# A change to a kernel

A Trainium2 kernel in raw Bass. Each change is traced through the code before it is run; then its result is given, and at the end why.

## The inputs

From the reference program:

~~~python
kernel_name = 'mk_gnn_ffn_d1_gnn_r8_961ee9'
~~~

The reference program's inputs, by name, type and shape:

~~~text
x: float32 [6250, 768]
src: int32 [100000]
dst: int32 [100000]
L0_gnn_W1: float32 [768, 768]
L0_gnn_b1: float32 [768]
L0_gnn_W2: float32 [768, 768]
L0_gnn_b2: float32 [768]
L0_ffn_phi: float32 [768, 32, 32]
L0_ffn_scale: float32 [1]
L0_ffn_w1: float32 [32, 768, 384]
L0_ffn_b1: float32 [32, 384]
L0_ffn_w2: float32 [32, 384, 768]
L0_ffn_b2: float32 [32, 768]
~~~

## The kernel

This version passes the check below. Parts that the changes do not touch are left out, as marked.

~~~python
from contextlib import ExitStack
import concourse.bass as bass
from concourse import mybir
F32 = mybir.dt.float32
F16 = mybir.dt.float16
I32 = mybir.dt.int32
ALU = mybir.AluOpType
ACT = mybir.ActivationFunctionType
AX_X = mybir.AxisListType.X
P = 128
N = 6250
D = 768
E = 100000
DC = D // P
NBR = (N + P - 1) // P
# ... lines 16 to 20 left out
CT = 17
CW = 18
NT = NBR * CT
ACCS = 4
# ... lines 25 to 30 left out
NS = 32
K = NX * NS
H = 384
HC = H // P
# ... lines 35 to 45 left out
def wait(eng, sem, value):
    if isinstance(value, int) and value <= 0:
        return
    eng.wait_ge(sem, value)
# ... lines 50 to 65 left out
class Chain:
    def __init__(self, eng, sem):
        self.eng, self.sem, self.n, self.base = eng, sem, 0, 0
    def at(self, base):
# ... lines 70 to 74 left out
def gnn_ffn(nc, x, src, dst, W1, b1, W2, b2, phi, scale, w1, eb1, w2, eb2, out):
# ... lines 76 to 84 left out
    with ExitStack() as top:
        def sb(name, shape, dt):
            return top.enter_context(nc.sbuf_tensor(name, shape, dt))
# ... lines 88 to 92 left out
        tab = sb("tab", [1, 4 * NBR], I32)
# ... lines 94 to 114 left out
        with ExitStack() as mid:
# ... lines 116 to 119 left out
            with ExitStack() as conv:
                def sbc(name, shape, dt):
                    return conv.enter_context(nc.sbuf_tensor(name, shape, dt))
                Ws = sbc("Ws", [P, 4 * DC * D], F16)
                brow1 = sbc("brow1", [P, D], F32)
                inv1 = sbc("inv1", [P, 1], F32)
                out2 = sbc("out2", [P, 1], F32)
# ... lines 127 to 132 left out
def prepare(nc, x, src, dst, src_pad, dst_pad, tab_dram, x_pad, acc, dloc, idx, tab, dinv, dinv_as,
            lnf, lnb, valid, ident16, iota_x, table1, W1, W2, w_in):
    with ExitStack() as ctx:
# ... lines 136 to 139 left out
        def sb(name, shape, dt):
            return ctx.enter_context(nc.sbuf_tensor(name, shape, dt))
        def ps(name, shape, dt):
            return ctx.enter_context(nc.psum_tensor(name, shape, dt))
        TR = 6
        WB = DC * K // D
# ... lines 146 to 151 left out
        ident32 = sb("ident32", [P, P], F32)
# ... lines 153 to 163 left out
        stage = arena[:, :].rearrange("p (s d) -> p s d", s=TR)
        ones16 = sb("ones16", [P, P], F16)
        zeros16 = sb("zeros16", [P, P], F16)
# ... lines 167 to 178 left out
        tiles = sb("tiles", [P, NBR], F32)
# ... lines 180 to 198 left out
        t_b = sb("t_b", [P, NBR], F32)
# ... lines 200 to 223 left out
        psC = ps("psC", [P, 512], F32)
# ... lines 225 to 239 left out
        rooted = sem("rooted")
# ... lines 241 to 268 left out
        with nc.Block() as block:
            @block.sync
            def _(sp):
# ... lines 272 to 297 left out
                for b in range(NBR):
# ... lines 299 to 301 left out
                    at = b - (WB + DC - 1)
                    if at >= 0 and at % 2 == 0 and at // 2 < 2 * DC:
                        half, c = divmod(at // 2, DC)
# ... lines 305 to 326 left out
            def _(act):
                for b in range(NBR):
# ... lines 329 to 331 left out
                    nc.scalar.activation(unused[:, b % 2, :], acc[:, b, :], ACT.Copy, accum_out=total[:, b:b + 1]).then_inc(totals, 1)
                act.wait_ge(totals, NBR)
                nc.scalar.activation(nmean[:, :], total[:, :], ACT.Copy, scale=-1.0 / D).then_inc(means, 1)
# ... lines 335 to 340 left out
                nc.scalar.activation(dinv[:, 0:NBR], deg[:, 0:NBR], ACT.Sqrt).then_inc(rooted, 1)
                act.wait_ge(var_ready, 1)
                nc.scalar.activation(rstd[:, :], rstd[:, :], ACT.Sqrt).then_inc(std_ready, 1)
                def normalise(b):
                    if b < NBR and by_scalar(b):
                        nc.scalar.activation(acc[:, b, :], acc[:, b, :], ACT.Identity, bias=lnb[:, b:b + 1], scale=lnf[:, b:b + 1]).then_inc(y_ready, 1)
# ... lines 347 to 350 left out
                for b in range(NBR):
# ... lines 352 to 356 left out
                    nc.scalar.activation(stage[:, b % TR, 0:D], acc[:, b, :], ACT.Copy).then_inc(row_hi, 1)
                    normalise(b + AHEAD)
            @block.tensor
            def _(pe):
                pe.wait_ge(consts, 5)
                pe.wait_ge(dst_f, 1)
                for q in range(QC):
                    mm = nc.tensor.transpose(psT[:, q * P:(q + 1) * P], work[:, q, :], ident32[:, :])
                mm.then_inc(dst_t, 1)
                nc.tensor.matmul(psD[:, 0:NBR], ident16[:, :], ones16[:, 0:NBR], start=True, stop=False, skip_group_check=True)
                def count(i):
                    for s in range(2):
# ... lines 369 to 371 left out
                        for t in range(HT):
                            mm = nc.tensor.matmul(psD[:, 0:NBR], oh_lo[:, s, :, t], oh_hi[:, s, :, t], start=False, stop=False, skip_group_check=True)
                        mm.then_inc(oh_used, 1)
                rounds(pe, nround, count)
                nc.tensor.matmul(psD[:, 0:NBR], zeros16[:, :], ones16[:, 0:NBR], start=False, stop=True, skip_group_check=True).then_inc(deg_done, 1)
                pe.wait_ge(deg_read, 2)
                nc.tensor.matmul(psC[:, 0:NBR], ones32[:, :], cnt[:, :], start=True, stop=True).then_inc(cnt_sum, 1)
# ... lines 379 to 381 left out
                for q in range(QC):
                    nc.tensor.transpose(psT[:, q * P:(q + 1) * P], work2[:, q, :], ident32[:, :])
                    mm = nc.tensor.transpose(psU[:, q * P:(q + 1) * P], work[:, q, :], ident32[:, :])
                mm.then_inc(tiles_t, 1)
            @block.vector
            def _(v):
# ... lines 388 to 392 left out
                v.memset(zeros16[:, :], 0.0).then_inc(consts, 1)
                v.memset(ones32[:, :], 1.0).then_inc(consts, 1)
                v.memset(ones_b[:, :], 1.0)
                v.memset(dloc[:, NT:NT + CW - CT], -1.0)
                v.memset(tab_i[:, :, 3:4], 0)
                v.wait_ge(iotas, 6)
                v.tensor_copy(iota_x[:, :, :], iota_j[:, :].unsqueeze(2).to_broadcast([P, P, CW])).then_inc(codes, 1)
                v.tensor_scalar(ident16[:, :], diff[:, :], 0.0, None, ALU.is_equal).then_inc(consts, 1)
                v.tensor_scalar(ident32[:, :], diff[:, :], 0.0, None, ALU.is_equal).then_inc(consts, 1)
# ... lines 402 to 414 left out
                def hot_nodes(i):
                    for s in range(2):
                        c = 2 * i + s
                        wait(v, oh_used, c - 1)
                        v.tensor_tensor(
                            oh_lo[:, s], iota_x[:, :, 0:HT],
                            lo16[:, bass.ds(c * HT, HT)].unsqueeze(1).to_broadcast([P, P, HT]), ALU.is_equal).then_inc(lo_ready, 1)
                        v.tensor_tensor(
                            oh_hi[:, s], iota_x[:, 0:NBR, 0:HT],
                            hi16[:, bass.ds(c * HT, HT)].unsqueeze(1).to_broadcast([P, NBR, HT]), ALU.is_equal).then_inc(hi_ready, 1)
# ... lines 425 to 430 left out
                link(v.tensor_tensor_scan(cum[:, :], ones_b[:, :], psC[:, 0:NBR], 0.0, ALU.mult, ALU.add))
                link(v.tensor_tensor(lead[:, :], cum[:, :], psC[:, 0:NBR], ALU.subtract))
                link(v.tensor_copy(int_b[:, :], lead[:, :]))
                link(v.tensor_scalar(int_b[:, :], int_b[:, :], 7, None, ALU.arith_shift_right))
                link(v.tensor_copy(ft[:, :], int_b[:, :]))
                link(v.tensor_scalar(cum[:, :], cum[:, :], -1.0, None, ALU.add))
                link(v.tensor_copy(int_b[:, :], cum[:, :]))
# ... lines 438 to 445 stand in the diff
                link(v.scalar_tensor_tensor(lack[:, :], over[:, :], -1.0, small[:, :], ALU.mult, ALU.mult))
                link(v.tensor_tensor(over[:, :], over[:, :], big[:, :], ALU.mult))
                for to, of in ((lack_s, lack), (over_s, over), (small_s, small), (big_s, big)):
                    link(v.tensor_tensor_scan(to[:, :], ones_b[:, :], of[:, :], 0.0, ALU.mult, ALU.add))
                link(v.tensor_tensor(lack_x[:, :], lack_s[:, :], lack[:, :], ALU.subtract))
                v.wait_ge(sq_ready, NBR)
                v.tensor_scalar(rstd[:, :], squares[:, :], 1.0 / D, EPS_LN, ALU.mult, ALU.add).then_inc(var_ready, 1)
                v.wait_ge(rooted, 1)
# ... lines 454 to 461 left out
                for q, row in enumerate((lack_x, over_s)):
                    v.tensor_tensor(pos_b[:, q, :], row[:, :], ident32[:, 0:NBR], ALU.mult).then_inc(placed, 1)
                link(v.scalar_tensor_tensor(t_b[:, :], small[:, :], FAR, over_s[:, :], ALU.mult, ALU.add))
                v.wait_ge(placed, 2)
                link(v.tensor_reduce(pos_of[:, :], pos_b, AX_X, ALU.add))
                link(v.tensor_scalar(cmp_b[:, 0, :], t_b[:, :], pos_of[:, 0:1], None, ALU.is_le))
                link(v.scalar_tensor_tensor(t_b[:, :], big[:, :], FAR, lack_x[:, :], ALU.mult, ALU.add))
                link(v.tensor_scalar(cmp_b[:, 1, :], t_b[:, :], pos_of[:, 1:2], None, ALU.is_lt))
# ... lines 470 to 472 left out
                for q in range(3):
                    v.tensor_scalar(diag_b[:, q, :], ident32[:, 0:NBR], found_b[:, q:q + 1], None, ALU.mult).then_inc(diag_r, 1)
# ... lines 475 to 482 left out
                link(v.scalar_tensor_tensor(own_b[:, :], own_b[:, :], float(CT), big[:, :], ALU.add, ALU.mult))
                link(v.tensor_tensor(t_b[:, :], tiles[:, :], small[:, :], ALU.mult))
                link(v.tensor_tensor(own_b[:, :], own_b[:, :], t_b[:, :], ALU.add))
                link(v.tensor_tensor(gave[:, :], tiles[:, :], own_b[:, :], ALU.subtract))
                link(v.tensor_tensor_scan(gave_s[:, :], ones_b[:, :], gave[:, :], 0.0, ALU.mult, ALU.add))
                link(v.tensor_tensor(gave_x[:, :], gave_s[:, :], gave[:, :], ALU.subtract))
                link(v.tensor_scalar(t_b[:, :], big_s[:, :], -1.0, None, ALU.add))
                link(v.tensor_copy(int_b[:, :], t_b[:, :]))
# ... lines 491 to 497 left out
                link(v.tensor_tensor(t_b[:, :], ft[:, :], gave[:, :], ALU.add))
                link(v.scalar_tensor_tensor(code_own[:, :], t_b[:, :], 8192.0, code_own[:, :], ALU.mult, ALU.add))
# ... lines 500 to 566 left out
                def low_halves(first, last):
                    for b in range(first, last):
# ... lines 569 to 574 left out
                        v.tensor_tensor(stage[:, b % TR, D:2 * D], acc[:, b, :], stage[:, b % TR, 0:D], ALU.subtract).then_inc(row_lo, 1)
# ... lines 576 to 613 left out
def own_sum(eng, tab, i):
    w = eng.value_load(tab[0:1, 4 * i + 1:4 * i + 2], min_val=0, max_val=255)
    return eng.snap(w >> 6).with_bounds(min_val=0, max_val=ACCS - 1)
def donor_sum(eng, tab, i):
    return eng.value_load(tab[0:1, 4 * i + 2:4 * i + 3], min_val=0, max_val=ACCS - 1)
def pieces(mem, sizes):
    at = 0
    for n in sizes:
        yield mem[:, at:at + n]
        at += n
def first_layer(nc, table, table2, w_in, b1, b2, phi, scale, Ws, brow, brow2, inv, out2, idx, dloc, tab, dinv, dinv_as, dinv_s2,
                dinv_g, phi_h, phi_l, scl, phi_f, phi_mem, ident16, iota_x, rows_mem, sums_mem, misc_mem):
    with ExitStack() as ctx:
        sems = phase_semaphores(nc, ctx)
# ... lines 628 to 630 left out
        def sb(name, shape, dt):
            return ctx.enter_context(nc.sbuf_tensor("a_" + name, shape, dt))
        acc, own, pick, tmp, v2, h2 = pieces(sums_mem, (ACCS * D, 2 * D, P * CW, D, D, D))
        acc = acc.rearrange("p (a d) -> p a d", a=ACCS)
        own = own.bitcast(F16).rearrange("p (s d) -> p s d", s=2)
        pick = pick.bitcast(F16).rearrange("p (s n t) -> p s n t", s=2, t=CW)
        v2 = v2.bitcast(F16).rearrange("p (h d) -> p h d", h=2)
        h2 = h2.bitcast(F16).rearrange("p (h d) -> p h d", h=2)
        ring = rows_mem[:, :].rearrange("p (t d) -> p t d", t=CT)
        W1s = tuple(p.rearrange("p (c d) -> p c d", c=DC) for p in pieces(Ws, (DC * D, DC * D)))
        W2s = tuple(p.rearrange("p (c d) -> p c d", c=DC) for p in pieces(Ws[:, 2 * DC * D:], (DC * D, DC * D)))
        Wf1 = phi_f[:, :, :].rearrange("p c k -> p (c k)")[:, 0:DC * D]
        Wf2 = phi_mem[:, 0:2 * DC * D].bitcast(F32)
        sqw = Ws[:, 2 * DC * D:].bitcast(F32)
        norm, sq0, sq1 = pieces(phi_mem[:, :].bitcast(F32), (K, K, K))
        sq = (sq0, sq1)
        SQ_AT = 4
        NORM_AT = SQ_AT + DC + 2
        RECIP_AT = NORM_AT + 1
# ... lines 650 to 653 left out
        zeros = sb("zeros", [P, 1], F32)
        ones32 = sb("ones32", [P, P], F32)
        f1 = sb("f1", [P, 1], F32)
        ident32 = sb("ident32", [P, P], F32)
# ... lines 658 to 660 left out
        mx = sb("mx", [P, 2], F32)
# ... lines 662 to 666 left out
        sc1 = sb("sc1", [P, 1], F32)
        sc2 = sb("sc2", [P, 1], F32)
        sh = sb("sh", [P, 1], F32)
        st = sb("st", [P, 1], F32)
        invh = sb("invh", [P, 1], F32)
        invt = sb("invt", [P, 1], F32)
        base = sb("base", [P, D], F32)
# ... lines 674 to 682 stand in the diff
        (cleared, picked, consumed, based, owned, evicted, zeroed, wiped, v_hi, v_lo, v_turned, vt_hi, vt_lo, prod1, biased, h_hi, h_f, h_lo, h_turned,
         ht_hi, ht_lo, prod2, t_hi, t_lo) = (sem(n) for n in (
             "cleared", "picked", "consumed", "based", "owned", "evicted", "zeroed", "wiped", "v_hi", "v_lo", "v_turned", "vt_hi", "vt_lo", "prod1", "biased",
             "h_hi", "h_f", "h_lo", "h_turned", "ht_hi", "ht_lo", "prod2", "t_hi", "t_lo"))
        w1_in, w2_in = w_in
        (b_in, p_in, ones, f1_r, bsq_r, sq2_r, col_part, f1_sum, col_sum, maxed, allmax, scaled, hi1, hi2, lo1, lo2,
         bound_r, bound_s, out_r, sqp_r, sqp_sum, normed, rooted, unit, hip, lop, f1_read, mx_turned, top_r, dve) = (sem(n) for n in (
             "b_in", "p_in", "ones", "f1_r", "bsq_r", "sq2_r", "col_part", "f1_sum", "col_sum", "maxed", "allmax", "scaled",
             "hi1", "hi2", "lo1", "lo2", "bound_r", "bound_s", "out_r", "sqp_r", "sqp_sum", "normed", "rooted", "unit", "hip", "lop", "f1_read", "mx_turned", "top_r", "dve"))
        ps_s = ps_t[:, :, :].rearrange("p h n -> p (h n)").bitcast(F32)
        def flat(ap):
            return ap[:, :, :].rearrange("p c n -> p (c n)")
        def acc_rows(a):
            return acc[:, bass.ds(a, 1), :].rearrange("p o d -> p (o d)")
        with nc.Block() as block:
            @block.sync
            def _(sp):
                for i in range(NBR + 3):
                    if i < NBR:
                        b = own_block(sp, tab, i)
                        wait(sp, based, 2 * (i - 1))
                        sp.dma_start(own[:, i % 2, :], table[bass.ds(b * P, P), :]).then_inc(self_in[i % 2], 16)
                    if i == 0:
                        sp.dma_start(brow[:, :], b1.rearrange("(o d) -> o d", o=1).to_broadcast([P, D])).then_inc(b_in, 16)
                    if i == SQ_AT - 1:
                        sp.wait_ge(lo1, 1)
                        sp.dma_start(phi_f[:, :, :], phi.rearrange("(c p) e s -> p c (e s)", p=P)).then_inc(p_in, 16)
                        sp.dma_start(scl[:, :], scale.rearrange("(o d) -> o d", o=1).to_broadcast([P, 1])).then_inc(p_in, 16)
                        sp.dma_start(brow2[:, :], b2.rearrange("(o d) -> o d", o=1).to_broadcast([P, D])).then_inc(p_in, 16)
                    j = i - 3
                    if j >= 0:
                        b = own_block(sp, tab, j)
                        sp.wait_ge(t_hi, j + 1)
                        sp.wait_ge(t_lo, j + 1)
                        sp.dma_start(table2[bass.ds(b * P, P), :], stage[:, j % 2, :]).then_inc(stored[j % 2], 16)
                sp.wait_ge(stored[0], 16 * ((NBR + 1) // 2))
                sp.wait_ge(stored[1], 16 * (NBR // 2))
            @block.gpsimd
            def _(pool):
                for k in range(NT):
                    t = k % CT
                    wait(pool, consumed, k - CT + 1)
                    pool.indirect_dma_start(out=ring[:, t, :], out_offset=None, in_=table,
# ... lines 726 to 734 stand in the diff
                        if c == 0:
                            act.wait_ge(p_in, 48)
                            act.wait_ge(lo2, 1)
                        wait(act, sqp_sum, c - 2)
                        nc.scalar.activation(norm if c == 0 else sq[c % 2], phi_f[:, c, :], ACT.Square).then_inc(sqp_r, 1)
                    c = i - HIGH_AT
                    if 0 <= c < DC:
# ... lines 742 to 748 stand in the diff
                nc.scalar.activation(u[:, :], brow[:, :], ACT.Square, accum_out=bsq[:, :]).then_inc(bsq_r, 1)
                act.wait_ge(w2_in, 16 * DC)
                act.wait_ge(f1_r, 1)
# ... lines 752 to 765 stand in the diff
                        if i == 0:
                            act.wait_ge(col_part, 1)
                            nc.scalar.activation(flat(W2s[0]), Wf2, ACT.Copy, scale=sc2[:, 0:1]).then_inc(hi2, 1)
                            act.wait_ge(bound_r, 1)
                            nc.scalar.activation(top2[:, :], top2[:, :], ACT.Sqrt).then_inc(bound_s, 1)
                    j = i - 1
                    if j >= 0:
                        act.wait_ge(prod2, j + 1)
# ... lines 774 to 780 stand in the diff
                    if i < NBR:
# ... lines 782 to 787 stand in the diff
                        nc.scalar.activation(h2[:, 0, :], u[:, :], ACT.Relu, scale=dinv_s2[:, bass.ds(b, 1)]).then_inc(h_hi, 1)
                        act.wait_ge(h_turned, i + 1)
                        act.wait_ge(prod1, i + 1)
                        nc.scalar.activation(vT[:, 0, :], ps_t[:, 0, 0:D], ACT.Copy).then_inc(ht_hi, 1)
            @block.vector
            def _(v):
                def choose(i):
                    v.tensor_tensor(pick[:, i % 2], iota_x[:, :, :],
                                    dloc[:, i * CT:i * CT + CW].unsqueeze(1).to_broadcast([P, P, CW]), ALU.is_equal).then_inc(picked, 1)
                link = Chain(v, dve)
                def weight_maxima():
                    v.wait_ge(w1_in, 16 * DC)
                    v.tensor_reduce(mx[:, 0:1], Wf1, AX_X, ALU.max, apply_absolute_value=True).then_inc(maxed, 1)
                    v.wait_ge(w2_in, 16 * DC)
                    v.tensor_reduce(mx[:, 1:2], Wf2, AX_X, ALU.max, apply_absolute_value=True).then_inc(maxed, 1)
                def weight_scales():
                    v.wait_ge(b_in, 16)
                    link(v.tensor_reduce(bm[:, :], brow[:, :], AX_X, ALU.max, apply_absolute_value=True))
                    v.wait_ge(mx_turned, 1)
                    link(v.tensor_reduce(top[:, :], ps_o[0:2, 0:P], AX_X, ALU.max))
                    v.tensor_scalar(top_d[:, :], ident32[0:2, 0:2], top[:, 0:1], None, ALU.mult).then_inc(top_r, 1)
                    v.wait_ge(allmax, 1)
                    link(v.tensor_copy(wm[:, :], ps_o[:, 512:514]))
                    link(v.scalar_tensor_tensor(bm[:, :], wm[:, 0:1], float(D), bm[:, :], ALU.mult, ALU.add))
                    power_scale(nc, v, link, wm[:, 0:1], pw[:, :], sc1[:, :], inv[:, :], TOP)
                    power_scale(nc, v, link, wm[:, 1:2], pw[:, :], sc2[:, :], out2[:, :], TOP)
# ... lines 814 to 817 left out
                def column_sums():
                    v.wait_ge(sq2_r, 1)
                    v.wait_ge(bsq_r, 1)
                    half = 3 * D
                    link(v.tensor_tensor(sqw[:, 0:half], sqw[:, 0:half], sqw[:, half:2 * half], ALU.add))
                    link(v.tensor_tensor(u[:, :], sqw[:, 0:D], sqw[:, D:2 * D], ALU.add))
                    v.tensor_tensor(u[:, :], u[:, :], sqw[:, 2 * D:3 * D], ALU.add).then_inc(col_part, 1)
                def weight_halves():
                    v.wait_ge(hi1, 1)
                    v.scalar_tensor_tensor(flat(W1s[1]), Wf1, sc1[:, 0:1], flat(W1s[0]), ALU.mult, ALU.subtract).then_inc(lo1, 1)
                    v.wait_ge(f1_sum, 1)
                    v.tensor_scalar(top2[:, :], ps_s[:, 0:1], 1.001 * D, None, ALU.mult).then_inc(f1_read, 1)
                    v.wait_ge(f1_read, 1)
                    link(v.tensor_tensor(top2[:, :], top2[:, :], bsq[:, :], ALU.add))
                    v.wait_ge(col_sum, 1)
                    link(v.tensor_reduce(col[:, :], ps_o[:, 0:D], AX_X, ALU.max))
                    link(v.scalar_tensor_tensor(top2[:, :], top2[:, :], 2.0, col[:, :], ALU.mult, ALU.mult))
                    v.nop().then_inc(bound_r, 1)
                def out_scales():
                    v.wait_ge(bound_s, 1)
                    power_scale(nc, v, link, top2[:, :], pw[:, :], st[:, :], invt[:, :], TOP)
                    link(v.tensor_tensor(out2[:, :], out2[:, :], invh[:, :], ALU.mult))
                    link(v.tensor_tensor(out2[:, :], out2[:, :], st[:, :], ALU.mult))
                    link(v.tensor_scalar(dinv_g[:, :], dinv[:, :], invt[:, 0:1], None, ALU.mult))
                    v.nop().then_inc(out_r, 1)
                def phi_parts(i):
# ... lines 844 to 848 left out
                    if i == NORM_AT:
                        v.wait_ge(rooted, 1)
# ... lines 851 to 856 left out
                    c = i - UNIT_AT
                    if 0 <= c < DC:
                        v.tensor_tensor(phi_f[:, c, :], phi_f[:, c, :], norm, ALU.mult).then_inc(unit, 1)
                    c = i - HIGH_AT - 1
                    if 0 <= c < DC:
                        v.wait_ge(unit, DC)
# ... lines 863 to 868 stand in the diff
                weight_maxima()
                v.memset(acc[:, :, :], 0.0).then_inc(cleared, 1)
# ... lines 871 to 884 stand in the diff
                column_sums()
                for i in range(NBR + 1):
                    if i < NBR:
                        b = own_block(v, tab, i)
                        to = donor_sum(v, tab, i)
                        v.wait_ge(consumed, CT * (i + 1))
                        wait(v, v_hi, i)
# ... lines 892 to 898 stand in the diff
                        if i == 0:
# ... lines 900 to 919 stand in the diff
                            v.scalar_tensor_tensor(flat(W2s[1]), Wf2, sc2[:, 0:1], flat(W2s[0]), ALU.mult, ALU.subtract).then_inc(lo2, 1)
                        v.wait_ge(prod1, i + 1)
                        wait(v, h_lo, i)
                        v.scalar_tensor_tensor(u[:, :], ps_o[:, 0:D], inv[:, 0:1], brow[:, :], ALU.mult, ALU.add).then_inc(biased, 1)
                        v.wait_ge(biased, i + 1)
                        v.tensor_scalar(tmp[:, :], u[:, :], dinv_s2[:, bass.ds(b, 1)], 0.0, ALU.mult, ALU.max).then_inc(h_f, 1)
                        v.wait_ge(h_f, i + 1)
                        v.wait_ge(h_hi, i + 1)
                        v.tensor_tensor(h2[:, 1, :], tmp[:, :], h2[:, 0, :], ALU.subtract).then_inc(h_lo, 1)
                        v.wait_ge(h_turned, i + 1)
# ... lines 930 to 1018 stand in the diff
                 rows_mem, sums_mem, misc_mem, w1, w2, w1_first, w2_place, w1_in, w2_in):
    with ExitStack() as ctx:
        sems = phase_semaphores(nc, ctx)
        def sem(name):
            sems.append(nc.alloc_semaphore("m_" + name))
            return sems[-1]
        def sb(name, shape, dt):
            return ctx.enter_context(nc.sbuf_tensor("m_" + name, shape, dt))
        RING = 14
        XN = 6
        DW = 4
# ... lines 1030 to 1033 left out
        acc, own, pick, tmp, xb = pieces(sums_mem, (ACCS * D, 2 * D, P * CW, D, 2 * D))
        acc = acc.rearrange("p (a d) -> p a d", a=ACCS)
        own = own.bitcast(F16).rearrange("p (s d) -> p s d", s=2)
        pick = pick.bitcast(F16).rearrange("p (s n t) -> p s n t", s=2, t=CW)
        xb = xb.rearrange("p (s d) -> p s d", s=2)
        ring = rows_mem[:, 0:RING * 2 * D].rearrange("p (t d) -> p t d", t=RING)
        zeros = sb("zeros", [P, 1], F32)
        base = sb("base", [P, D], F32)
        xn = sb("xn", [P, XN, 2, D], F16)
        xT = sb("xT", [P, 2, D], F16)
        lg, dwf, cst = pieces(misc_mem, (K, K, K))
        cst = cst.bitcast(F16)
        dw = sb("dw", [P, DW, 2, K], F16)
# ... lines 1047 to 1057 left out
        part = ctx.enter_context(nc.psum_tensor("m_part", [P, 3 * 512], F32))
        ps_t = ctx.enter_context(nc.psum_tensor("m_ps_t", [P, 1024], F16))
        ps_l = ctx.enter_context(nc.psum_tensor("m_ps_l", [P, K], F32))
        ps_s = ctx.enter_context(nc.psum_tensor("m_ps_s", [P, 2, 512], F32))
# ... lines 1062 to 1066 left out
        (cleared, picked, consumed, based, evicted, zeroed, wiped, scaled_u, x2_r, stats, var_r, rooted, coef, xn_hi, xn_f, xn_lo, hi_turned, lo_turned,
         xt_hi, xt_lo, logits, lg_r, maxed, shifted, expd, cexp, zs, dwf_r, dw_hi, dw_lo, rz_r, cw_hi, cw_lo, unit_r, added) = (sem(n) for n in (
             "cleared", "picked", "consumed", "based", "evicted", "zeroed", "wiped", "scaled_u", "x2_r", "stats", "var_r", "rooted", "coef", "xn_hi", "xn_f",
             "xn_lo", "hi_turned", "lo_turned", "xt_hi", "xt_lo", "logits", "lg_r", "maxed", "shifted", "expd", "cexp", "zs", "dwf_r", "dw_hi",
             "dw_lo", "rz_r", "cw_hi", "cw_lo", "unit_r", "added"))
        dve = sem("dve")
        OWN = ((0, 0, 512), (1024, 512, D))
        DON = ((512, 0, 512), (1280, 512, D))
        def acc_rows(a):
            return acc[:, bass.ds(a, 1), :].rearrange("p o d -> p (o d)")
# ... lines 1077 to 1092 left out
        with nc.Block() as block:
            @block.sync
            def _(sp):
                for i in range(NBR + 3):
                    if i < NBR:
                        b = own_block(sp, tab, i)
                        wait(sp, based, 2 * (i - 1))
                        sp.dma_start(own[:, i % 2, :], table[bass.ds(b * P, P), :]).then_inc(self_in[i % 2], 16)
                    j = i - 2
                    if 0 <= j < NBR:
                        b2 = own_block(sp, tab, j)
                        sp.wait_ge(x2_r, j + 1)
                        sp.dma_start(x2_dram[bass.ds(b2 * P, P), :], xb[:, j % 2, :]).then_inc(x2_out[j % 2], 16)
                    if i < NBR:
                        wait(sp, xn_f, i - 1)
                        wait(sp, x2_out[i % 2], 16 * (i // 2))
                        sp.dma_start(xb[:, i % 2, :], x_pad[bass.ds(b * P, P), :]).then_inc(x_in[i % 2], 16)
# ... lines 1110 to 1114 left out
                    if 0 <= k < NBR:
# ... lines 1116 to 1118 left out
                        sp.dma_start(cw_dram[bass.ds(b3 * P, P), :], cst[:, :]).then_inc(cw_out, 16)
                sp.wait_ge(x2_out[0], 16 * ((NBR + 1) // 2))
                sp.wait_ge(x2_out[1], 16 * (NBR // 2))
                sp.wait_ge(evicted, 2 * NBR)
                sp.wait_ge(zeroed, NBR)
# ... lines 1124 to 1137 left out
            def _(act):
                def wipe():
                    nc.scalar.activation(part[:, :], zeros[:, :].to_broadcast([P, 3 * 512]), ACT.Copy).then_inc(wiped, 1)
# ... lines 1141 to 1179 left out
            def _(v):
                link = Chain(v, dve)
                def choose(i):
                    v.tensor_tensor(pick[:, i % 2], iota_x[:, :, :],
                                    dloc[:, i * CT:i * CT + CW].unsqueeze(1).to_broadcast([P, P, CW]), ALU.is_equal).then_inc(picked, 1)
# ... lines 1185 to 1211 left out
                for i in range(1, last):
                    j, k = i - 1, i - 2
                    if 0 <= j < NBR:
                        b = own_block(v, tab, j)
                        to = donor_sum(v, tab, j)
# ... lines 1217 to 1219 left out
                        theirs = acc_rows(to)
# ... lines 1221 to 1291 left out
            def _(pe):
                for i in range(last):
                    j, k = i - 1, i - 2
                    def steps(first, stop):
                        if i >= NBR:
                            return
                        for t in range(first, stop):
                            n = CT * i + t
                            pe.wait_ge(gathered[n % RING], 16 * (n // RING + 1))
                            bit = pe.snap((w >> t) & 1)
                            to = (pe.snap(bit << 9), pe.snap(bit << 8))
                            for half in range(2):
                                for (at, f, e), off in zip(OWN, to):
                                    mm = nc.tensor.matmul(part[:, bass.ds(off + at, e - f)], pick[:, i % 2, :, t],
                                                          ring[:, n % RING, half * D + f:half * D + e],
                                                          start=False, stop=(t == CT - 1 and half == 1), skip_group_check=True)
                            mm.then_inc(consumed, 1)
                    def unit(n):
# ... lines 1310 to 1316 left out
                        for q in bins:
                            for xh, dh in ((0, 0), (0, 1), (1, 0)):
                                mm = nc.tensor.matmul(ps_s[:, u % 2, :], spread(xn[:, q % XN, xh, :], DC)[:, c, :], dw[:, q % DW, dh, a:a + 512],
# ... lines 1320 to 1323 left out
                    if 0 <= k < NBR:
# ... lines 1325 to 1327 left out
                        for c in range(DC):
                            for half, ph in ((0, phi_h), (0, phi_l), (1, phi_h)):
                                for a in (0, 512):
                                    mm = nc.tensor.matmul(ps_l[:, a:a + 512], xT[:, half, c * P:(c + 1) * P], ph[:, c, a:a + 512],
# ... lines 1332 to 1342 left out
                    if 0 <= j < NBR:
                        pe.wait_ge(xn_hi, j + 1)
                        wait(pe, xt_lo, j)
                        for c in range(DC):
                            mm = nc.tensor.transpose(ps_t[:, c * P:(c + 1) * P], xn[:, j % XN, 0, c * P:(c + 1) * P], ident16[:, :])
# ... lines 1348 to 1350 left out
                    if 0 <= j < NBR:
                        pe.wait_ge(xn_lo, j + 1)
                        pe.wait_ge(xt_hi, j + 1)
                        for c in range(DC):
                            mm = nc.tensor.transpose(ps_t[:, c * P:(c + 1) * P], xn[:, j % XN, 1, c * P:(c + 1) * P], ident16[:, :])
# ... lines 1356 to 1360 left out
def mixture(nc, w1, eb1, w2, eb2, slots, cw_dram, part_dram, x2_dram, ident16, out, rows_mem, w1_first, w1_second, w2s, w1_head, w2_head, iota_x, idx):
    with ExitStack() as ctx:
# ... lines 1363 to 1366 left out
        def sb(name, shape, dt):
            return ctx.enter_context(nc.sbuf_tensor("e_" + name, shape, dt))
        NG = NX // G
        HG = NG // 2
        HK = KC // 2
        RT = 4 + DC
# ... lines 1373 to 1392 left out
        ident32 = sb("ident32", [P, P], F32)
# ... lines 1394 to 1397 left out
        mx = sb("mx", [P, 2], F32)
# ... lines 1399 to 1405 left out
        ps_h = ctx.enter_context(nc.psum_tensor("e_ph", [P, 512], F32))
        ps_g = ctx.enter_context(nc.psum_tensor("e_pg", [P, 512], F32))
        ps_e = ctx.enter_context(nc.psum_tensor("e_pe", [P, 1024], F32))
        ps_o = ctx.enter_context(nc.psum_tensor("e_po", [P, 2, 1024], F32))
# ... lines 1410 to 1471 left out
        with nc.Block() as block:
            @block.sync
            def _(sp):
# ... lines 1475 to 1483 left out
                def turned_weights(k):
# ... lines 1485 to 1488 left out
                    for half in range(2):
                        at = half * K + h * HK * P
# ... lines 1491 to 1514 left out
            def _(pool):
# ... lines 1516 to 1523 left out
                for g in range(HG + 1, NG):
                    at = next(k for k, e in up_at.items() if e == g)
# ... lines 1526 to 1574 left out
            def _(v):
# ... lines 1576 to 1593 left out
                def scale(half):
# ... lines 1595 to 1639 left out
            def _(pe):
                def up_product(g):
# ... lines 1642 to 1644 left out
                    for c in range(DC):
                        for q in range(G):
                            mm = nc.tensor.matmul(ps_h[NS * q:NS * (q + 1), 0:H], slots[:, c, g * P + NS * q:g * P + NS * (q + 1)], w1s[g % 2][:, q, c, :],
                                                  start=(c == 0), stop=(c == DC - 1))
                    mm.then_inc(up, 1)
                def turn(g):
                    pe.wait_ge(ident_r, 1)
                    pe.wait_ge(act_r, g + 1)
                    wait(pe, back, g)
                    for c in range(HC):
                        mm = nc.tensor.transpose(ps_g[:, c * P:(c + 1) * P], spread(hb[:, :], HC)[:, c, :], ident32[:, :])
                    mm.then_inc(turned, 1)
                def down_product(g):
# ... lines 1658 to 1661 left out
                    for c in range(HC):
                        for a, e in ((0, 512), (512, D)):
                            for q in range(G):
                                mm = nc.tensor.matmul(ps_e[NS * q:NS * (q + 1), a:e], hT[:, c * P + NS * q:c * P + NS * (q + 1)], w2s[:, q, c, a:e],
                                                      start=(c == 0), stop=(c == HC - 1))
                    mm.then_inc(down, 1)
                def product(k):
                    h = units[k][1]
                    pe.wait_ge(cw_in[k % RT], 32 * (k // RT + 1))
                    free_product(pe, k - 2)
                    for c in range(HK):
                        pe.wait_ge(e_hi, HK * h + c + 1)
                        pe.wait_ge(e_lo, HK * h + c + 1)
                        for half, ee in ((0, eh), (0, el), (1, eh)):
                            for a, e in ((0, 512), (512, D)):
                                mm = nc.tensor.matmul(ps_o[:, k % 2, a:e], cT[k % RT][:, half * HK + c, :], ee[:, HK * h + c, a:e],
                                                      start=(c == 0 and half == 0 and ee is eh), stop=(c == HK - 1 and half == 1))
                    mm.then_inc(prod, 1)
# ... lines 1680 to 1708 left out
~~~

## The check

Each version is built for the chip and then run in the instruction-level simulator with its race detector on. The run must end, and the outputs must be finite and agree with the reference within bounds. A version can fail by a data race, a semaphore race, a deadlock, NaN or inf, wrong values, a read of memory that it has not written, or a refusal by the build. The simulator fills memory that was never written with NaN and refuses most reads of bytes that still belong to an earlier tile. The race detector takes semaphore waits and drains, with what follows from them, as order. Queue order serves between TensorE's matmuls and transposes, except in the row-tile case below; on another engine it does not order a compute instruction's write after an earlier compute instruction's read, whatever the distance. It also counts as data races, when nothing orders them, two engines on one PSUM bank and 32-partition quadrant, reads included; two matmuls from different row tiles of one tiling mode into one bank and quadrant; and two Pool instructions in which different Q7 cores both read or both write the same 16 partitions, the cores being counted from each operand's start partition. A wait on an engine's compute instruction covers its earlier compute instructions. Most reads of SBUF or PSUM bytes last written under another tensor's name are refused, padding included.

## Change 1, to the kernel above

~~~diff
--- before.py
+++ after.py
@@ -438,8 +438,7 @@
                 link(v.tensor_scalar(int_b[:, :], int_b[:, :], 7, None, ALU.arith_shift_right))
                 link(v.tensor_copy(tiles[:, :], int_b[:, :]))
                 link(v.tensor_tensor(tiles[:, :], tiles[:, :], ft[:, :], ALU.subtract))
-                link(v.tensor_scalar(t_b[:, :], psC[:, 0:NBR], 0.5, None, ALU.is_gt))
-                link(v.scalar_tensor_tensor(tiles[:, :], tiles[:, :], 1.0, t_b[:, :], ALU.add, ALU.mult))
+                link(v.tensor_scalar(tiles[:, :], tiles[:, :], 1.0, 1.0, ALU.add, ALU.max))
                 link(v.tensor_scalar(big[:, :], tiles[:, :], float(CT), None, ALU.is_gt))
                 link(v.tensor_scalar(small[:, :], tiles[:, :], float(CT), None, ALU.is_le))
                 link(v.tensor_scalar(over[:, :], tiles[:, :], -float(CT), None, ALU.add))
@@ -674,9 +673,15 @@
         vT, u, stage = pieces(misc_mem, (D, D, 2 * D))
         vT = vT.bitcast(F16).rearrange("p (h d) -> p h d", h=2)
         stage = stage.bitcast(F16).rearrange("p (s d) -> p s d", s=2)
-        part = ctx.enter_context(nc.psum_tensor("a_part", [P, 2 * 1024], F32))
+        zeros16 = sb("zeros16", [P, P], F16)
+        part = ctx.enter_context(nc.psum_tensor("a_part", [P, 3 * 512], F32))
         ps_t = ctx.enter_context(nc.psum_tensor("a_ps_t", [P, 2, 1024], F16))
-        ps_o = ctx.enter_context(nc.psum_tensor("a_ps_o", [P, 1024], F32))
+        ps_both = ctx.enter_context(nc.psum_tensor("a_ps_o", [P, 3 * 512], F32))
+        ps_o, ps_q = ps_both[:, 0:2 * D - 512], ps_both[:, D:2 * D]
+        PIECES1 = ((0, 512), (512, D))
+        PIECES2 = ((1024 - D, D), (0, 1024 - D))
+        OWN = ((0, 0, 512), (512, 512, D))
+        DON = ((1024, 0, 512), (D, 512, D))
         gathered = [sem(f"gathered{t}") for t in range(CT)]
         self_in = [sem(f"self{s}") for s in range(2)]
         stored = [sem(f"stored{s}") for s in range(2)]
@@ -726,9 +731,10 @@
                                             in_offset=bass.IndirectOffsetOnAxis(ap=idx[:, k:k + 1], axis=0)).then_inc(gathered[t], 16)
             @block.scalar
             def _(act):
-                def wipe():
-                    for at in (0, 1024):
-                        nc.scalar.activation(part[:, at:at + D], zeros[:, :].to_broadcast([P, D]), ACT.Copy).then_inc(wiped, 1)
+                def clear_own_sum(i):
+                    a = own_sum(act, tab, i)
+                    act.wait_ge(based, 2 * i + 1)
+                    nc.scalar.activation(acc_rows(a), zeros[:, :].to_broadcast([P, D]), ACT.Copy).then_inc(zeroed, 1)
                 def phi_parts(i):
                     c = i - SQ_AT
                     if 0 <= c < DC:
@@ -742,7 +748,7 @@
                         act.wait_ge(unit, DC)
                         nc.scalar.activation(phi_h[:, c, :], phi_f[:, c, :], ACT.Copy, scale=US).then_inc(hip, 1)
                 act.wait_ge(cleared, 1)
-                wipe()
+                nc.scalar.activation(part[:, :], zeros[:, :].to_broadcast([P, 3 * 512]), ACT.Copy).then_inc(wiped, 1)
                 act.wait_ge(w1_in, 16 * DC)
                 nc.scalar.activation(sqw, Wf1, ACT.Square, accum_out=f1[:, :]).then_inc(f1_r, 1)
                 act.wait_ge(b_in, 16)
@@ -752,14 +758,10 @@
                 nc.scalar.activation(sqw, Wf2, ACT.Square).then_inc(sq2_r, 1)
                 act.wait_ge(scaled, 1)
                 nc.scalar.activation(flat(W1s[0]), Wf1, ACT.Copy, scale=sc1[:, 0:1]).then_inc(hi1, 1)
+                clear_own_sum(0)
                 for i in range(NBR + 1):
                     if i < NBR:
                         b = own_block(act, tab, i)
-                        a = own_sum(act, tab, i)
-                        act.wait_ge(based, 2 * i + 1)
-                        nc.scalar.activation(acc_rows(a), zeros[:, :].to_broadcast([P, D]), ACT.Copy).then_inc(zeroed, 1)
-                        act.wait_ge(evicted, i + 1)
-                        wipe()
                         act.wait_ge(owned, i + 1)
                         wait(act, v_turned, i)
                         nc.scalar.activation(v2[:, 0, :], tmp[:, :], ACT.Copy, scale=dinv_as[:, bass.ds(b, 1)]).then_inc(v_hi, 1)
@@ -774,7 +776,7 @@
                         if j == 0:
                             act.wait_ge(out_r, 1)
                         wait(act, stored[j % 2], 16 * (j // 2))
-                        nc.scalar.activation(stage[:, j % 2, 0:D], ps_o[:, 0:D], ACT.Copy, scale=out2[:, 0:1]).then_inc(t_hi, 1)
+                        nc.scalar.activation(stage[:, j % 2, 0:D], ps_q, ACT.Copy, scale=out2[:, 0:1]).then_inc(t_hi, 1)
                     if i == NORM_AT - 1:
                         act.wait_ge(normed, 1)
                         nc.scalar.activation(norm, ps_s[:, 0:K], ACT.Sqrt).then_inc(rooted, 1)
@@ -782,6 +784,8 @@
                         act.wait_ge(v_turned, i + 1)
                         wait(act, prod2, i)
                         nc.scalar.activation(vT[:, 0, :], ps_t[:, 0, 0:D], ACT.Copy).then_inc(vt_hi, 1)
+                        if i + 1 < NBR:
+                            clear_own_sum(i + 1)
                         phi_parts(i)
                         act.wait_ge(biased, i + 1)
                         wait(act, h_turned, i)
@@ -863,6 +867,7 @@
                         v.wait_ge(hip, c + 1)
                         v.scalar_tensor_tensor(phi_l[:, c, :], phi_f[:, c, :], US, phi_h[:, c, :], ALU.mult, ALU.subtract).then_inc(lop, 1)
                 v.memset(zeros[:, :], 0.0).then_inc(cleared, 1)
+                v.memset(zeros16[:, :], 0.0).then_inc(ones, 1)
                 choose(0)
                 v.memset(ones32[:, :], 1.0).then_inc(ones, 1)
                 v.tensor_copy(ident32[:, :], ident16[:, :]).then_inc(ones, 1)
@@ -871,14 +876,14 @@
                 choose(1)
                 def add_own_rows(i):
                     a = own_sum(v, tab, i)
-                    wait(v, evicted, i)
+                    wait(v, evicted, 2 * i)
                     wait(v, zeroed, i)
                     wait(v, owned, i)
                     v.wait_ge(self_in[i % 2], 16 * (i // 2 + 1))
                     v.tensor_tensor(base[:, :], acc_rows(a), own[:, i % 2, 0:D], ALU.add).then_inc(based, 1)
                     v.wait_ge(based, 2 * i + 1)
                     v.tensor_tensor(base[:, :], base[:, :], own[:, i % 2, D:2 * D], ALU.add).then_inc(based, 1)
-                v.wait_ge(ones, 2)
+                v.wait_ge(ones, 3)
                 weight_scales()
                 v.wait_ge(cleared, 2)
                 add_own_rows(0)
@@ -892,7 +897,9 @@
                         v.wait_ge(based, 2 * i + 2)
                         v.tensor_tensor(tmp[:, :], part[:, 0:D], base[:, :], ALU.add).then_inc(owned, 1)
                         v.wait_ge(zeroed, i + 1)
-                        v.tensor_tensor(acc_rows(to), acc_rows(to), part[:, 1024:1024 + D], ALU.add).then_inc(evicted, 1)
+                        theirs = acc_rows(to)
+                        for at, f, e in DON:
+                            v.tensor_tensor(theirs[:, f:e], theirs[:, f:e], part[:, at:at + e - f], ALU.add).then_inc(evicted, 1)
                         v.wait_ge(v_hi, i + 1)
                         wait(v, v_turned, i)
                         v.scalar_tensor_tensor(v2[:, 1, :], tmp[:, :], dinv_as[:, bass.ds(b, 1)], v2[:, 0, :], ALU.mult, ALU.subtract).then_inc(v_lo, 1)
@@ -900,20 +907,21 @@
                             weight_halves()
                         if i == 1:
                             out_scales()
+                    if i + 2 < NBR:
+                        choose(i + 2)
+                    if i < NBR:
+                        v.wait_ge(v_turned, i + 1)
+                        wait(v, prod2, i)
+                        v.tensor_copy(vT[:, 1, :], ps_t[:, 1, 0:D]).then_inc(vt_lo, 1)
                     j = i - 1
                     if j >= 0:
                         v.wait_ge(prod2, j + 1)
                         v.wait_ge(t_hi, j + 1)
-                        v.scalar_tensor_tensor(stage[:, j % 2, D:2 * D], ps_o[:, 0:D], out2[:, 0:1], stage[:, j % 2, 0:D],
+                        v.scalar_tensor_tensor(stage[:, j % 2, D:2 * D], ps_q, out2[:, 0:1], stage[:, j % 2, 0:D],
                                                ALU.mult, ALU.subtract).then_inc(t_lo, 1)
-                    if i + 2 < NBR:
-                        choose(i + 2)
                     if i + 1 < NBR:
                         add_own_rows(i + 1)
                     if i < NBR:
-                        v.wait_ge(v_turned, i + 1)
-                        wait(v, prod2, i)
-                        v.tensor_copy(vT[:, 1, :], ps_t[:, 1, 0:D]).then_inc(vt_lo, 1)
                         phi_parts(i)
                         if i == 0:
                             v.wait_ge(hi2, 1)
@@ -930,89 +938,110 @@
                         v.tensor_copy(vT[:, 1, :], ps_t[:, 1, 0:D]).then_inc(ht_lo, 1)
             @block.tensor
             def _(pe):
-                def product(Ws):
+                def product(to, a, z, Ws):
                     for c in range(DC):
                         for half, Wp in ((0, Ws[0]), (0, Ws[1]), (1, Ws[0])):
-                            for a, z in ((0, 512), (512, D)):
-                                mm = nc.tensor.matmul(ps_o[:, a:z], vT[:, half, c * P:(c + 1) * P], Wp[:, c, a:z],
-                                                      start=(c == 0 and half == 0 and Wp is Ws[0]), stop=(c == DC - 1 and half == 1))
+                            mm = nc.tensor.matmul(to[:, a:z], vT[:, half, c * P:(c + 1) * P], Wp[:, c, a:z],
+                                                  start=(c == 0 and half == 0 and Wp is Ws[0]), stop=(c == DC - 1 and half == 1))
                     return mm
                 def turn(rows):
                     for half in range(2):
                         for c in range(DC):
                             mm = nc.tensor.transpose(ps_t[:, half, c * P:(c + 1) * P], rows[:, half, c * P:(c + 1) * P], ident16[:, :])
                     return mm
+                def turn_sums(j):
+                    pe.wait_ge(v_hi, j + 1)
+                    pe.wait_ge(v_lo, j + 1)
+                    wait(pe, ht_hi, j)
+                    wait(pe, ht_lo, j)
+                    turn(v2).then_inc(v_turned, 1)
                 for i in range(NBR + 2):
+                    j = i - 1
+                    has_rows = 0 <= j < NBR
+                    late = i in (1, NORM_AT)
+                    first, second, third = (5, 9, 14) if late else (0, 4, 12)
                     def steps(first, last):
                         if i >= NBR:
                             return
                         for t in range(first, last):
                             pe.wait_ge(gathered[t], 16 * (i + 1))
-                            to = pe.snap(((w >> t) & 1) << 10)
-                            for half in range(2):
-                                for a, z in ((0, 512), (512, D)):
-                                    mm = nc.tensor.matmul(part[:, bass.ds(to + a, z - a)], pick[:, i % 2, :, t], ring[:, t, half * D + a:half * D + z],
-                                                          start=False, stop=(t == CT - 1 and half == 1), skip_group_check=True)
+                            if t == 0:
+                                nc.tensor.matmul(part[:, 1024:1024 + P], pick[:, i % 2, :, 0], zeros16[:, :],
+                                                 start=True, stop=False, skip_group_check=True)
+                                for half in range(2):
+                                    for at, f, e in OWN:
+                                        mm = nc.tensor.matmul(part[:, at:at + e - f], pick[:, i % 2, :, 0], ring[:, 0, half * D + f:half * D + e],
+                                                              start=(half == 0), stop=False, skip_group_check=True)
+                            else:
+                                bit = pe.snap((w >> t) & 1)
+                                to = (pe.snap(bit << 10), pe.snap(bit << 8))
+                                for half in range(2):
+                                    for (at, f, e), off in zip(OWN, to):
+                                        mm = nc.tensor.matmul(part[:, bass.ds(off + at, e - f)], pick[:, i % 2, :, t],
+                                                              ring[:, t, half * D + f:half * D + e],
+                                                              start=False, stop=(t == CT - 1 and half == 1), skip_group_check=True)
                             mm.then_inc(consumed, 1)
                     if i < NBR:
                         w = pe.value_load(tab[0:1, 4 * i:4 * i + 1], min_val=0, max_val=2 ** CT)
                     if i >= 2:
                         pe.wait_ge(ht_hi, i - 1)
                         pe.wait_ge(ht_lo, i - 1)
-                        pe.wait_ge(biased, i - 1)
                         if i == 2:
                             pe.wait_ge(lo2, 1)
-                        product(W2s).then_inc(prod2, 1)
+                        for a, z in PIECES2:
+                            mm = product(ps_q, a, z, W2s)
+                        mm.then_inc(prod2, 1)
                     if i == NORM_AT:
                         pe.wait_ge(sqp_sum, DC - 1)
                         for at in (0, 512):
                             mm = nc.tensor.matmul(ps_s[:, at:at + 512], ones32[:, :], norm[:, at:at + 512], start=True, stop=True)
                         mm.then_inc(normed, 1)
+                    if has_rows and not late:
+                        turn_sums(j)
                     if i < NBR:
-                        pe.wait_ge(wiped, 2 * i + 2)
+                        if i == 0:
+                            pe.wait_ge(wiped, 1)
+                            pe.wait_ge(ones, 3)
+                        wait(pe, owned, i)
+                        wait(pe, evicted, 2 * i)
                         pe.wait_ge(picked, i + 1)
-                    steps(0, 5)
-                    if i == 0:
-                        pe.wait_ge(ones, 2)
-                        pe.wait_ge(maxed, 2)
-                        nc.tensor.transpose(ps_o[0:2, 0:P], mx[:, :], ident32[:, :]).then_inc(mx_turned, 1)
+                    steps(0, first)
                     if i == 1:
-                        pe.wait_ge(ones, 2)
                         pe.wait_ge(f1_r, 1)
                         nc.tensor.matmul(ps_s[:, 0:1], ones32[:, :], f1[:, :], start=True, stop=True).then_inc(f1_sum, 1)
                         pe.wait_ge(col_part, 1)
-                        for a, z in ((0, 512), (512, D)):
+                        for a, z in PIECES1:
                             mm = nc.tensor.matmul(ps_o[:, a:z], ones32[:, :], u[:, a:z], start=True, stop=True)
                         mm.then_inc(col_sum, 1)
-                    if 0 <= i - 1 < NBR:
-                        pe.wait_ge(v_hi, i)
-                        pe.wait_ge(v_lo, i)
-                        wait(pe, ht_hi, i - 1)
-                        wait(pe, ht_lo, i - 1)
+                        pe.wait_ge(f1_read, 1)
+                    if i == NORM_AT:
+                        pe.wait_ge(rooted, 1)
+                    if has_rows and late:
+                        turn_sums(j)
+                    steps(first, second)
+                    if i == 0:
+                        pe.wait_ge(maxed, 2)
+                        nc.tensor.transpose(ps_o[0:2, 0:P], mx[:, :], ident32[:, :]).then_inc(mx_turned, 1)
+                    if has_rows:
+                        pe.wait_ge(vt_hi, i)
+                        pe.wait_ge(vt_lo, i)
+                        wait(pe, biased, i - 1)
                         if i == 1:
-                            pe.wait_ge(f1_read, 1)
-                        if i == NORM_AT:
-                            pe.wait_ge(rooted, 1)
-                        turn(v2).then_inc(v_turned, 1)
-                    steps(5, 9)
+                            pe.wait_ge(lo1, 1)
+                            pe.wait_ge(bound_r, 1)
+                        product(ps_o, 0, 512, W1s)
+                        wait(pe, t_hi, i - 1)
+                        wait(pe, t_lo, i - 1)
+                        product(ps_o, 512, D, W1s).then_inc(prod1, 1)
+                    steps(second, third)
                     if i == 0:
                         pe.wait_ge(top_r, 1)
                         nc.tensor.matmul(ps_o[:, 512:514], ones32[0:2, :], top_d[:, :], start=True, stop=True).then_inc(allmax, 1)
-                    if 0 <= i - 1 < NBR:
-                        pe.wait_ge(vt_hi, i)
-                        pe.wait_ge(vt_lo, i)
-                        wait(pe, t_hi, i - 1)
-                        wait(pe, t_lo, i - 1)
-                        if i == 1:
-                            pe.wait_ge(lo1, 1)
-                            pe.wait_ge(bound_r, 1)
-                        product(W1s).then_inc(prod1, 1)
-                    steps(9, 14)
-                    if 0 <= i - 1 < NBR:
+                    if has_rows:
                         pe.wait_ge(h_hi, i)
                         pe.wait_ge(h_lo, i)
                         turn(h2).then_inc(h_turned, 1)
-                    steps(14, CT)
+                    steps(third, CT)
 def spread(rows, n):
     return rows.rearrange("p (d c) -> p c d", c=n)
 def second_layer(nc, table, idx, dloc, tab, dinv_g, brow, valid, phi_h, phi_l, scl, slots, ident16, iota_x, x_pad, x2_dram, cw_dram,
~~~

### Trace

1. Hunks in diff order.
 - `prepare`: `tiles` gets a floor of 1; the `t_b` mask goes.
 - PSUM: `part` becomes 3 banks, `ps_both` 3 banks with views `ps_o` and `ps_q`; `zeros16` is new; `PIECES1/2`, `OWN`, `DON`.
 - ACT: per-block `wipe` goes, one initial wipe stays; `clear_own_sum` moves after `vt_hi`; `t_hi` reads `ps_q`.
 - DVE: `ones` gets a third increment; `evicted` counts 2 per block; `vt_lo` moves before `t_lo`.
 - PE: start flags at tile 0, `turn_sums` early or late, split products, new waits.

2. Space. `part` 6 KiB, `ps_t` 2*1024*2 = 4 KiB, `ps_both` 6 KiB: 16 KiB, 8 banks, the same total as 8+4+4. `zeros16` adds 256 B of SBUF. The view `ps_o` is columns 0:1024 and `ps_q` is 768:1536. PIECES1 covers 0:512 (bank 0) and 512:768 (bank 1). PIECES2 is (256,768), absolute 1024:1536 (bank 2), and (0,256), absolute 768:1024 (bank 1). No matmul crosses a bank.

3. Own and donor layout. OWN is 0:512 and 512:768. With bit 1 the offsets are 1024 and 256, giving 1024:1536 and 768:1024, which match DON. Both dynamic ranges stay in one bank.

4. Does bank 1 of `ps_both` conflict? Product 2 of block i-2 writes 768:1024 after `ht_hi` and `ht_lo` reach i-1. The removed `biased` wait is implied: DVE issues and waits on `biased` before `ht_lo`. Product 1 of block i-1 writes 512:768 only after `t_hi` and `t_lo` reach i-1, so the ACT and DVE reads of `ps_q` are over. DVE reads `ps_o` after `prod1`, hence after those too. Each group finishes before the other group's start clears bank 1. Closed.

5. Early uses of `ps_o`. At i=0 `mx_turned` follows `maxed` 2 and `allmax` follows `top_r`. At i=1 `col_sum` follows `col_part`, which DVE emits after reading `wm`. Product 1 waits for `bound_r`, after the `col` read. Closed.

6. `ps_s` aliases both banks of `ps_t`. At i=1 `late` is true, so `turn_sums(0)` comes after `f1_read`. At NORM_AT it comes after `rooted`, while ACT issues `rooted` in trip NORM_AT-1 before it waits for `v_turned` NORM_AT. PE has already given `prod2` and `normed` by then. No cycle.

7. `ones`: DVE emits `zeros16`, `ones32`, `ident32`; PE and DVE both wait for 3. PE reads `zeros16` only after it. Both operands of the new matmul are F16, output fp32, 128 columns.

8. `part` reuse. Block 0 waits for `wiped` 1. Block i waits for `owned` i and `evicted` 2i: block 1 needs 1 and 2, block 48 needs 48 and 96. DVE adds 2 evictions per trip, so all reads of the previous block are over before the start flags. The waits close both bytes and banks.

9. Zeroing. `clear_own_sum(0)` waits for `based` 1 and gives `zeroed` 1. In trip i, `clear_own_sum(i+1)` waits for `based` 2i+3 and gives i+2. DVE's `add_own_rows(i+1)` needs `zeroed` i+1, already given, and emits `based` 2i+3 without needing i+2. Block 1's eviction needs `zeroed` 2: ACT reaches it after `v_turned` 1, which PE gives after `steps(0, 5)` of i=1. PE then needs `vt_hi`, before the clear. At i=48 no further clear is made. No deadlock. Before the clear, `based` also covers the earlier evictions into that slot on DVE.

10. DVE order. Trip i waits for `v_turned` i+1, from PE trip i+1 after product 2 of block i-1; that needs `ht_lo` i, given in DVE trip i-1. `vt_lo` keeps its `prod2` i wait for `vT`. `t_lo` then waits for `t_hi`, which ACT gives after `prod2` i. PE's second half of product 1 waits for both. `choose(i + 2)` overwrites the slot of block i after `consumed` CT*(i+1). Closed.

11. Start flags. The Trainium skill's PSUM page says a start matmul clears has_written over the whole 2 KiB bank on the written quadrants and leaves unwritten bytes. At t=0 the zero matmul clears bank 2, the own matmuls with half 0 clear banks 0 and 1; half 1 accumulates. A later donor write therefore overwrites first, then accumulates. Tile 0 must be own: the floor of 1 in `tiles` serves that for an empty block, for which the old code gave 0.

12. What do donor columns hold if no bit of `w` is set? The zero matmul rewrites only 1024:1152. Columns 1152:1536 and 768:1024 keep the previous block's finite donor sum, and DVE adds them to `acc_rows(to)`. The initial full wipe makes block 0 read zeros, so NaN is excluded. A spare tile marked as a donor with an all-zero `pick` would overwrite them with zeros; a block with 17 own tiles would not. About 15.95 tiles of edges per block, cut at global tile borders, makes such blocks common if edges are spread evenly. Whether this hurts depends on the slot that the table names for a block that gives nothing: a live sum would be polluted, a slot nobody reads would not. Those table lines (470 to 472, 475 to 482, 491 to 497, 500 to 566) are left out. The printed lines prove no wrong value here; this stays the main risk.

13. First hunk again: for a nonempty block (cum-1)>>7 minus lead>>7 is at least 0, so adding 1 gives the same value as before. An empty block now takes one tile; its own picks come from `dloc`, whose table lines are left out.

14. Weighing. Waits, banks and start flags all close. The riskiest new access is DVE's read of `part[:, at:at + e - f]` for DON in a block without donor tiles: the initial wipe and `evicted` make it finite and ordered, while its harmlessness rests on the unseen destination slot. The forecast is a pass, with wrong values as the rival.

Verdict before the run: it passes the check (chance of passing: 62 in 100).

### Result

The version passed the check. It also gave the right result on a Trainium2 chip.

## Why change 1 passed

A near version failed with a data race:

~~~text
PsumBankConflict: PSUM bank conflict (core 0): PE WRITE(a_ps_o) and the earlier DVE READ(a_ps_o) both use PSUM bank 6, partitions 0-31, and nothing orders them: the earlier instruction is DVE instruction #382 and engine PE is only synchronized with DVE instructions through #381.
[cut]
~~~

From that version to this one:

~~~diff
--- before.py
+++ after.py
@@ -680,5 +680,5 @@
         ps_o, ps_q = ps_both[:, 0:2 * D - 512], ps_both[:, D:2 * D]
         PIECES1 = ((0, 512), (512, D))
-        PIECES2 = ((0, 1024 - D), (1024 - D, D))
+        PIECES2 = ((1024 - D, D), (0, 1024 - D))
         OWN = ((0, 0, 512), (512, 512, D))
         DON = ((1024, 0, 512), (D, 512, D))
@@ -939,10 +939,9 @@
             @block.tensor
             def _(pe):
-                def product(to, pieces_of, Ws):
+                def product(to, a, z, Ws):
                     for c in range(DC):
                         for half, Wp in ((0, Ws[0]), (0, Ws[1]), (1, Ws[0])):
-                            for a, z in pieces_of:
-                                mm = nc.tensor.matmul(to[:, a:z], vT[:, half, c * P:(c + 1) * P], Wp[:, c, a:z],
-                                                      start=(c == 0 and half == 0 and Wp is Ws[0]), stop=(c == DC - 1 and half == 1))
+                            mm = nc.tensor.matmul(to[:, a:z], vT[:, half, c * P:(c + 1) * P], Wp[:, c, a:z],
+                                                  start=(c == 0 and half == 0 and Wp is Ws[0]), stop=(c == DC - 1 and half == 1))
                     return mm
                 def turn(rows):
@@ -988,9 +987,9 @@
                         pe.wait_ge(ht_hi, i - 1)
                         pe.wait_ge(ht_lo, i - 1)
-                        wait(pe, t_hi, i - 2)
-                        wait(pe, t_lo, i - 2)
                         if i == 2:
                             pe.wait_ge(lo2, 1)
-                        product(ps_q, PIECES2, W2s).then_inc(prod2, 1)
+                        for a, z in PIECES2:
+                            mm = product(ps_q, a, z, W2s)
+                        mm.then_inc(prod2, 1)
                     if i == NORM_AT:
                         pe.wait_ge(sqp_sum, DC - 1)
@@ -1031,5 +1030,8 @@
                             pe.wait_ge(lo1, 1)
                             pe.wait_ge(bound_r, 1)
-                        product(ps_o, PIECES1, W1s).then_inc(prod1, 1)
+                        product(ps_o, 0, 512, W1s)
+                        wait(pe, t_hi, i - 1)
+                        wait(pe, t_lo, i - 1)
+                        product(ps_o, 512, D, W1s).then_inc(prod1, 1)
                     steps(second, third)
                     if i == 0:
~~~

`ps_both` has three banks. `ps_o` columns 512:768 and `ps_q` columns 0:256 (absolute 768:1024) share the middle one, bank 6 if the tensors are placed in printed order. In trip i, PE writes 512:768 for block i-1 while DVE may still read `ps_q` for the `t_lo` of block i-2. The lines `wait(pe, t_hi, i - 1)` and `wait(pe, t_lo, i - 1)`, before `product(ps_o, 512, D, W1s)`, order the two.

The near version had no such wait there. It waited for `t_lo` i-2 before product 2, which covers block i-3 only. `vt_lo` did not help, because DVE now issues it before `t_lo`; the `vt_lo` copy is likely #381 and the `t_lo` read #382. ACT's `t_hi` was already covered by `vt_hi`, issued later in the same ACT trip, so `t_lo` is the wait that matters.

Dropping the waits before product 2 is safe: product 1 of trip i-1 already waited for `t_lo` i-2. Running `PIECES2` bank by bank and reordering it are not needed for this order.

The rule is in the check's text, in the message and in the Trainium skill's PSUM page: two engines on one bank and quadrant collide when nothing orders them, even at different columns.

The trace in hindsight. The forecast was right. Step 4 decided it: it names the shared bank and the `t_hi` and `t_lo` waits before the second half of product 1, and step 10 notes that `vt_lo` now precedes `t_lo`. Step 14 nevertheless named the donor read as riskiest, not this bank.
Step 12, "About 15.95 tiles": 100000 / 128 / 49 is 15.94. Its "makes such blocks common" is a guess, and its destination slot rests on left-out table lines. The pass shows that stale donor columns did no harm beyond the bounds on the inputs run; which slot such blocks name is still not printed. Step 13's picks of an empty block also rest on left-out lines. Step 11's "A later donor write therefore overwrites first" does not hold for columns 1024:1152: the zero matmul has just set their bits, so the first donor write adds to its zeros there, with the same value.

To carry over. When two products come to share a PSUM bank at disjoint columns and the copy the producer waits for is moved ahead of another read of that bank, check that every write into the shared bank is ordered after the last read, for example by a wait on that read or on a later compute instruction of its engine, with the count of the right block.
